# A change to a kernel

A Trainium2 kernel in raw Bass. Each change is traced through the code before it is run; then its result is given, and at the end why.

## The inputs

The reference program's inputs, by name, type and shape:

~~~text
x: float32 [4, 256, 256]
ctx_2048: float32 [4, 64, 256]
itok_BxS_0_1023: int32 [4, 256]
L0_xattn_ln_w: float32 [256]
L0_xattn_ln_b: float32 [256]
L0_xattn_wq: float32 [2048, 256]
L0_xattn_wq_scale: float32 []
L0_xattn_q_in_scale: float32 [256]
L0_xattn_wqx: float32 [2048, 256]
L0_xattn_wqx_scale: float32 []
L0_xattn_qx_in_scale: float32 [256]
L0_xattn_wk: float32 [1024, 256]
L0_xattn_wk_scale: float32 []
L0_xattn_k_in_scale: float32 [256]
L0_xattn_wv: float32 [1024, 256]
L0_xattn_wv_scale: float32 []
L0_xattn_v_in_scale: float32 [256]
L0_xattn_w_kv_x: float32 [2048, 256]
L0_xattn_qln_w: float32 [128]
L0_xattn_qln_b: float32 [128]
L0_xattn_kln_w: float32 [128]
L0_xattn_kln_b: float32 [128]
L0_xattn_qxln_w: float32 [128]
L0_xattn_qxln_b: float32 [128]
L0_xattn_kxln_w: float32 [128]
L0_xattn_kxln_b: float32 [128]
L0_xattn_wproj: float32 [256, 4096]
L0_xattn_proj_w_scale: float32 []
L0_xattn_proj_in_scale: float32 []
L0_xattn_proj_smooth: float32 [4096]
L0_ffn_gate_weight: float32 [32, 256]
L0_ffn_gate_up_proj: float32 [32, 192, 256]
L0_ffn_down_proj: float32 [32, 256, 96]
L0_ffn_similarity: float32 [32, 32]
L1_xattn_W_kvc: float32 [256, 64]
L1_xattn_W_dq: float32 [256, 96]
L1_xattn_W_uq: float32 [96, 2048]
L1_xattn_W_qr: float32 [96, 1024]
L1_xattn_W_uk: float32 [64, 2048]
L1_xattn_W_kr: float32 [64, 64]
L1_xattn_W_uv: float32 [64, 2048]
L1_xattn_W_o: float32 [2048, 256]
L1_ffn_wq_gate: int32 [704, 256]
L1_ffn_s_gate: float32 [704]
L1_ffn_wq_up: int32 [704, 256]
L1_ffn_s_up: float32 [704]
L1_ffn_wq_down: int32 [256, 704]
L1_ffn_s_down: float32 [256]
~~~

## The kernel

This version passes the check below. Parts that the changes do not touch are left out, as marked.

~~~python
from contextlib import ExitStack
import concourse.bass as bass
from concourse import mybir
import numpy as np
ALU = mybir.AluOpType
ACT = mybir.ActivationFunctionType
F32 = mybir.dt.float32
FR = mybir.dt.float32r
BF = mybir.dt.bfloat16
U16 = mybir.dt.uint16
U32 = mybir.dt.uint32
I32 = mybir.dt.int32
X = mybir.AxisListType.X
EPS = 1e-5
NEG = 1e30
STEPS = 16
# ... lines 17 to 28 left out
        self.sem = ctx.enter_context(nc.semaphore(name))
        self.at = {k: by * (i + 1) for i, k in enumerate(keys)}
class Once:
    def __init__(self, e, banks=None):
        self.e, self.banks, self.seen = e, banks, {}
    def wait_ge(self, sem, value):
        if self.seen.get(sem.name, 0) < value:
            self.e.wait_ge(sem, value)
            self.seen[sem.name] = value
    def filled(self, key):
        b, n = self.banks.ended[key]
        self.wait_ge(self.banks.full[b], n)
        return b
    def emptied(self, key):
        b, n = self.banks.at[key]
        self.wait_ge(self.banks.free[b], n)
class Steps:
    def __init__(self, sem):
        self.sem, self.n = sem, 0
    def up(self):
        self.n += 1
        return self.n
# ... lines 51 to 138 left out
FFN = [(j, h) for h in range(2) for j in range(6)]
# ... lines 140 to 195 left out
class Banks:
    def __init__(self, nc, ctx):
        self.full = [ctx.enter_context(nc.semaphore(f"full{b}")) for b in range(8)]
        self.free = [ctx.enter_context(nc.semaphore(f"free{b}")) for b in range(8)]
        self.n, self.m = [0] * 8, [0] * 8
        self.at, self.ended = {}, {}
    def fill(self, key, b, counted=True):
        self.n[b] += 1
        self.m[b] += counted
        self.at[key], self.ended[key] = (b, self.n[b]), (b, self.m[b])
    def ring(self, keys, banks, counted=True):
# ... lines 207 to 212 left out
def program(nc, A, out):
    ctx = ExitStack()
    with ctx:
        def sb(name, shape, dt, c=ctx):
            return c.enter_context(nc.sbuf_tensor(name, shape, dt))
        def sem(name):
            return ctx.enter_context(nc.semaphore(name))
        def count(name, keys, by=1):
            return Count(nc, ctx, name, keys, by)
        PS = ctx.enter_context(nc.psum_tensor("PS", [128, 8, 512], F32))
        xt = sb("xt", [128, 8, 256], F32)
        idf = sb("idf", [128, 128], F32)
        ctxT = sb("ctxT", [128, 2, 256], F32)
# ... lines 226 to 237 left out
        wkvc = sb("l_wkvc", [128, 2, 64], F32)
        wkr = sb("l_wkr", [64, 2, 128], F32)
        tb_ = sb("l_tb", [128, 512 + 128 + 64], F32)
        KA = sb("l_KA", [128, 256], F32)
        K2 = sb("l_K2", [128, 256], F32)
        kt = sb("l_kt", [128, 2, 256], F32)
        KZ = sb("l_KZ", [128, 4, 2, 64], F32)
        BDK = sb("l_BDK", [128, 4, 128], F32)
# ... lines 246 to 249 left out
        with c0:
# ... lines 251 to 281 left out
            kxT = sb("kxT", [128, 2, 256], F32, c0)
            sm = [sb(f"sm{i}", [128, 3, 8], F32, c0) for i in range(5)]
# ... lines 284 to 296 stand in the diff
        CB = [KM[:, z, :, :].rearrange("p a b -> p (a b)") for z in range(4)]
        share = nc.dram_tensor("share", (32, 1024), F32).ap()
        c1 = ExitStack()
        with c1:
            wuq = sb("l_wuq", [128, 16, 96], F32, c1)
            wuk = sb("l_wuk", [128, 16, 64], F32, c1)
# ... lines 303 to 325 left out
        c2 = ExitStack()
        with c2:
            fsc = sb("f_sc", [128, 12 + 256], F32, c2)
            seg = sb("l_seg", [128, 8], I32, c2)
            segf = sb("l_segf", [128, 8], F32, c2)
            mk = sb("l_mk", [128, 8, 64], F32, c2)
            x2T = sb("l_x2T", [128, 2, 1024], F32, c2)
# ... lines 333 to 339 stand in the diff
            fsg = [sb(f"f_sg{i}", [128, 512], F32, c2) for i in range(3)]
            fhh = [sb(f"f_hh{i}", [128, 512], FR, c2) for i in range(3)]
            fhl = [sb(f"f_hl{i}", [128, 512], FR, c2) for i in range(3)]
        flat = lambda t: t[:].rearrange("p a b -> p (a b)")
        pre = [prea[:, i, :] for i in range(14)]
# ... lines 345 to 349 left out
        fdh, fdl = (flat(xq[z])[:, 0:1536].rearrange("p (j n) -> p j n", j=6) for z in (2, 3))
# ... lines 351 to 354 left out
        B = Banks(nc, ctx)
        two = lambda s, k: [("values", s, k)] if k < 4 else [("values", s, k, 0), ("values", s, k, 1)]
# ... lines 357 to 372 left out
        B.ring(fills(moe_order, {
            "xs": lambda bb: [("xs", bb)], "absorb": lambda z: [("aw", z)] if z < 2 else [],
            "turn_oh": lambda: [("oh", 0), ("oh", 1)], "rows": lambda: [("rr", 0), ("rr", 1)],
            "turn_cw": lambda: [("cw", 0), ("cw", 1)]}), (6, 7, 5))
        B.ring([("aw", 2), ("aw", 3)], (6, 7))
        for bb in range(4):
# ... lines 379 to 388 stand in the diff
                B.fill(key, 6 + (key[0] == "lo" or key == ("ft", 3)))
            elif key[0] in ("fg", "fu"):
                B.fill(key, 2 * (FFN.index(key[1:]) % 2) + (key[0] == "fu"))
            else:
                B.fill(key, rest.index(key) % 6)
        for bb in range(4):
            B.fill(("y2", bb), 4 + bb, False)
        full, free = B.full, B.free
# ... lines 397 to 422 left out
        zeroed = sem("zeroed")
        turned_k = sem("turned_k")
        keys_in = sem("keys_in")
# ... lines 426 to 435 left out
        h_lo = count("h_lo", MOE)
        downed = count("downed", MOE)
# ... lines 438 to 444 stand in the diff
        xn_f = count("xn_f", range(4))
        ft_hi = count("ft_hi", range(4))
        f_hi = count("f_hi", FFN)
        f_low = count("f_low", FFN)
        downed_f = count("downed_f", FFN)
        done = count("done", range(4))
        ended = count("ended", (2, 3))
# ... lines 452 to 463 left out
        tb_in, q_in, r_in, router_in, sim_in = sem("tb_in"), sem("q_in"), sem("r_in"), sem("router_in"), sem("sim_in")
# ... lines 465 to 492 left out
        def tensor(e):
            w = Once(e)
            def fill(key):
                b, n = B.at[key]
                if n > 1:
                    w.wait_ge(free[b], n - 1)
                return b
            def emptied(key):
                b, n = B.at[key]
                w.wait_ge(free[b], n)
# ... lines 503 to 580 left out
            def turn(s, k):
# ... lines 582 to 590 left out
                else:
# ... lines 592 to 594 left out
                    t.then_inc(full[b], 1)
            def values(s, k):
                gp, bb = s // 4, s % 4
                if k < 4:
# ... lines 599 to 605 left out
                    t.then_inc(full[b], 1)
                else:
                    banks = [fill(("values", s, k, h)) for h in range(2)]
                    emptied(("turn", s, k))
                    emptied(("vx", gp))
                    for g in range(2):
                        for h, b in enumerate(banks):
                            rows = slice(64 * h, 64 * h + 64)
                            t = e.matmul(PS[:, b, g * 256:(g + 1) * 256], vx[rows, bb, g * 128:(g + 1) * 128],
                                         PT[(5 * s + k) % 4][rows, g, :], start=True, stop=True)
                            if g:
                                t.then_inc(full[b], 1)
            def project(s, p):
# ... lines 619 to 625 left out
                for c in range(2):
                    for j in (2 * p, 2 * p + 1):
                        for W in (PH, PL):
                            t = e.matmul(PS[:, b, c * 256:(c + 1) * 256], cat[:, j, c * 128:(c + 1) * 128], W[:, j, :],
                                         start=(j == 0 and W is PH and c == 0), stop=(j == 7 and W is PL),
                                         skip_group_check=True)
                t.then_inc(projected.sem, 1)
            def keys():
# ... lines 634 to 640 stand in the diff
                    for bb in range(4):
                        for k in range(2):
                            t = e.matmul(PS[o:o + 64, b, bb * 64:(bb + 1) * 64], ctxT[:, k, bb * 64:(bb + 1) * 64],
                                         wkvc[:, k, :], start=(k == 0), stop=(k == 1))
                t.then_inc(full[b], 1)
            def keys_r():
# ... lines 647 to 650 left out
                t.then_inc(full[b], 1)
# ... lines 652 to 656 left out
            def turn_rows(b, bb):
# ... lines 658 to 661 left out
                t.then_inc(full[b], 1)
            def front(W, h, gu, b):
# ... lines 664 to 669 left out
                t.then_inc(full[b], 1)
# ... lines 671 to 677 left out
            def logits(bb):
# ... lines 679 to 689 left out
                if bb == 3:
                    t.then_inc(full[b], 1)
# ... lines 692 to 694 left out
            attention_order(lambda kind, *a: attention[kind](*a))
            def absorb(z):
# ... lines 697 to 703 stand in the diff
                for z in range(2):
                    b = fill(("oh", z))
# ... lines 706 to 708 left out
                    t.then_inc(full[b], 1)
            def rows():
                w.wait_ge(sim_ready, 1)
                for z in range(2):
# ... lines 713 to 716 left out
                    t.then_inc(full[b], 1)
            def turn_cw():
                w.wait_ge(combined, 1)
                for z in range(2):
# ... lines 721 to 723 left out
                    t.then_inc(full[b], 1)
            def back(h, hh, hl, D, first, last, each=None):
                for cc in range(4):
                    ch = 4 * h + cc
                    for p, (a, wi) in enumerate(((hh, 0), (hh, 1), (hl, 0))):
                        t = e.matmul(PS[:, 4 + ch // 2, ch % 2 * 256:ch % 2 * 256 + 256], a[:, cc * 128:(cc + 1) * 128], D[wi],
                                     start=(first and p == 0 and ch % 2 == 0), stop=(last and p == 2), skip_group_check=True)
                    if each and cc % 2:
                        t.then_inc(each.sem, 1)
                return t
            def down(j, h):
# ... lines 735 to 741 left out
                back(h, mhh[n % 3], mhl[n % 3], dn_of(j), j == 0, j == 23).then_inc(downed.sem, 1)
            def outmix():
                w.wait_ge(wo_in, 32)
                for z in range(4):
# ... lines 746 to 761 stand in the diff
            def turn2(bb):
                b = fill(("lt", bb))
                w.wait_ge(xn_l.sem, xn_l.at[bb // 2])
                turn_rows(b, bb)
            def compress(bb):
                b = fill(("qc", bb))
                emptied(("lt", bb))
                for k in range(2):
                    t = e.matmul(PS[0:96, b, 0:256], wdq[:, k, :], x2T[:, k, bb * 256:(bb + 1) * 256], start=(k == 0), stop=(k == 1))
# ... lines 771 to 789 stand in the diff
                             KM[0:96, bb, 8 * z:8 * z + 8, :].rearrange("p h t -> p (h t)"), start=True, stop=False,
                             skip_group_check=True)
                    for p in range(4 * z, 4 * z + 4):
                        t = e.matmul(PS[:, b, p % 4 * 128:p % 4 * 128 + 128], QR[bb % 2][:, p, cc:cc + 128],
                                     KZ[:, bb, :, :].rearrange("p a t -> p (a t)"), start=False, stop=True,
                                     skip_group_check=True)
                    t.then_inc(full[b], 1)
            def turn_p(c):
                w.wait_ge(scaled_l.sem, scaled_l.at[c])
                for z in range(2):
# ... lines 800 to 802 left out
                    t.then_inc(full[b], 1)
            def values2(bb):
# ... lines 805 to 814 stand in the diff
                    emptied(("lv", bb, z))
                    emptied(("bp", z))
# ... lines 817 to 820 left out
                t.then_inc(full[b], 1)
            def f_turn(bb):
                b = fill(("ft", bb))
                w.wait_ge(xn_f.sem, xn_f.at[bb])
                turn_rows(b, bb)
            def f_front(j, h):
                w.wait_ge(f_lo.sem, f_lo.at[j])
# ... lines 828 to 834 stand in the diff
                n = FFN.index((j, h))
                if j == 0:
                    for bb in (2 * h, 2 * h + 1):
                        fill(("y2", bb))
# ... lines 839 to 848 stand in the diff
        def scalar(e):
            w = Once(e, B)
            ac = Steps(sem("scalar_steps"))
            def copy(dst, src):
                return e.activation(dst, src, ACT.Copy)
            for o, n in ((vec, "vec"), (sca, "sca"), (ln8, "ln8"), (smo, "smo")):
                e.dma_start(o[:], A[n]).then_inc(vec_in, 16)
            e.dma_start(idf[:], A["idf"]).then_inc(id_in, 16)
            e.dma_start(ctxT[:], A["ctxT"].rearrange("(k p) t -> p k t", p=128)).then_inc(ctx_in, 16)
            def load_w(gp, j):
                src, landed, value = staged(("w", gp, j))
                s, o = (0, 0, 1, 1, 2, 3)[j], slice(j * 256, (j + 1) * 256)
                scale = [vec[:, 4 + 2 * s + k:5 + 2 * s + k] for k in range(2)]
# ... lines 862 to 869 left out
                else:
# ... lines 871 to 874 left out
                    copy(WH[:, :, o], src[:]).then_inc(w_hi.sem, 1)
# ... lines 876 to 887 left out
            def div(n):
# ... lines 889 to 893 left out
                for i in (2 * z, 2 * z + 1):
                    for k in range(2):
                        o = (i % 2 * 2 + k) * 256
                        t = e.activation(yq[n][:, o:o + 256], PS[:, b, k * 256:(k + 1) * 256], ACT.Identity,
                                         scale=sw[:, i, k:k + 1], bias=sb_[:, i, k:k + 1])
# ... lines 899 to 935 left out
            def take_p2(s, j):
# ... lines 937 to 943 left out
                e.activation(dst[:, o:o + 2, :].rearrange("p a b -> p (a b)"), PS[:, b, :], ACT.Identity,
                             scale=ln8[:, v:v + 1], bias=ln8[:, v + 1:v + 2]).then_inc(free[b], 1)
            def exps(s, k):
                P_, m = P[k], sm[k]
                if k < 4:
# ... lines 949 to 952 left out
                    for c in range(2):
                        t = e.activation(P_[:, c, :], PS[:, b, c * 256:(c + 1) * 256], ACT.Exp,
                                         bias=m[:, 0, c:c + 1], accum_out=m[:, 1, c:c + 1])
# ... lines 956 to 967 left out
            def take_values(s, k):
                gp = s // 4
                w.wait_ge(prepared, 2)
                if k < 4:
# ... lines 972 to 976 left out
                    e.activation(yT[:, k, :], PS[:, b, 0:256], ACT.Copy,
                                 scale=ismo[:, 8 * gp + k:8 * gp + k + 1]).then_inc(free[b], 1)
                else:
                    for h in range(2):
# ... lines 981 to 983 left out
                        for g in range(2):
                            j = 4 + 2 * g + h
                            t = e.activation(yT[:, j, :], PS[:, b, g * 256:(g + 1) * 256], ACT.Copy,
                                             scale=ismo[:, 8 * gp + j:8 * gp + j + 1])
                        t.then_inc(free[b], 1)
            def load_p(gp, p):
                two = slice(2 * p, 2 * p + 2)
# ... lines 991 to 993 left out
                copy(PH[:, two, :].rearrange("p a b -> p (a b)"), pst[p]).then_inc(p_hi.sem, 1)
            def load_gu(j):
# ... lines 996 to 1003 left out
                copy(flat(WH)[:, o:o + 512], flat(src)).then_inc(gu_hi.sem, 1)
            def split_x(bb):
                b = w.filled(("xs", bb))
                w.filled(("p1", 3, 7, PARTS[-1]))
                copy(xq[0][:, :, bb * 256:(bb + 1) * 256],
                     PS[:, b, :].rearrange("p (k t) -> p k t", k=2)).then_inc(xs_hi.sem, 1)
# ... lines 1010 to 1020 stand in the diff
                copy(flat(kt), PS[:, b, :]).then_inc(free[b], 1)
# ... lines 1022 to 1029 stand in the diff
                e.activation(pre[2 * j + h], PS[:, b, :], ACT.Silu).then_inc(free[b], 1)
                b = w.filled(("u", j, h))
                if n > 3:
                    w.wait_ge(*multiplied(pairs[n - 2]))
                copy(up_of(n), PS[:, b, :]).then_inc(free[b], 1)
# ... lines 1035 to 1067 left out
            for n in range(len(units) + 5):
# ... lines 1069 to 1080 left out
                rows = (2 * ((s + 2) % 4), 2 * ((s + 2) % 4) + 1) if s + 2 < STEPS and k < 3 else ()
# ... lines 1082 to 1092 left out
                if s == 14 and k == 0:
                    w.wait_ge(gate_in, 16)
                    copy(flat(gh), gst[:]).then_inc(gate_hi, 1)
# ... lines 1096 to 1134 left out
                if s == 15 and k == 1:
                    load_gu(3)
# ... lines 1137 to 1143 stand in the diff
                w.wait_ge(weighed.sem, weighed.at[j, h])
                if n > 2:
                    w.wait_ge(downed.sem, downed.at[MOE[n - 3]])
                copy(mhh[n % 3][:], src).then_inc(h_hi.sem, 1)
            for n, (j, h) in enumerate(EARLY):
                early(j, h)
                if n == 1:
                    split_x(3)
                    w.emptied("lg")
                    e.activation(pr[:], pr[:], ACT.Exp).then_inc(exped_r, 1)
# ... lines 1154 to 1157 left out
                if n == 4:
                    for z in range(2):
                        b = w.filled(("oh", z))
                        copy(OT[:, 4 * z:4 * z + 4, :].rearrange("p a b -> p (a b)"), PS[:, b, :]).then_inc(free[b], 1)
# ... lines 1162 to 1168 left out
                if n == 13:
                    for z in range(2):
                        b = w.filled(("cw", z))
                        copy(cwT[:, z * 512:(z + 1) * 512], PS[0:32, b, :]).then_inc(free[b], 1)
            for n, (j, h) in enumerate(MOE):
                if j >= NPRE:
# ... lines 1175 to 1178 left out
                    e.activation(msg[n % 3][:], PS[:, b, :], ACT.Silu).then_inc(free[b], 1)
                if (j, h) == (NPRE + 2, 0):
                    w.wait_ge(weighed.sem, weighed.at[j, h])
                    e.dma_start(wuv, A["wuv"]).then_inc(wo_in, 16)
                    e.dma_start(wo, A["wo"]).then_inc(wo_in, 16)
# ... lines 1184 to 1190 stand in the diff
                    split_h(n - 1)
                if n == 2:
# ... lines 1193 to 1195 left out
            for z in range(4):
                b = w.filled(("bp", z))
                copy(Bp[:, 2 * z:2 * z + 2, :].rearrange("p a b -> p (a b)"), PS[:, b, :]).then_inc(free[b], 1)
# ... lines 1199 to 1205 stand in the diff
            def take_lt(bb):
                b = w.filled(("lt", bb))
                copy(x2T[:, :, bb * 256:(bb + 1) * 256], PS[:, b, :].rearrange("p (k t) -> p k t", k=2)).then_inc(free[b], 1)
            def take_qc(bb):
                b = w.filled(("qc", bb))
                copy(qcT[:, bb * 256:(bb + 1) * 256], PS[0:96, b, 0:256]).then_inc(free[b], 1)
            def exps2(c):
# ... lines 1213 to 1219 stand in the diff
                if c > 1:
                    w.filled(("lv", c // 2 - 1, 3))
                for z in range(2):
                    b = w.filled(("lp", c, z))
                    copy(PT1[:, 4 * z:4 * z + 4, c % 2 * 128:c % 2 * 128 + 128],
                         PS[:, b, :].rearrange("p (a t) -> p a t", a=4)).then_inc(free[b], 1)
            def take_lv(bb):
# ... lines 1227 to 1229 left out
                for z in range(4):
                    b = w.filled(("lv", bb, z))
                    copy(CT[:, 2 * z:2 * z + 2, :].rearrange("p a b -> p (a b)"), PS[:, b, :]).then_inc(free[b], 1)
            def split_f(bb):
# ... lines 1234 to 1257 stand in the diff
                if n < 8:
                    exps2(n)
# ... lines 1260 to 1273 left out
        def vector(e):
            w = Once(e, B)
            dv = Steps(sem("vector_start"))
            def rsqrt_begin(v, y, signal):
                e.tensor_scalar(v, v, EPS, None, ALU.add).then_inc(dv.sem, 1)
# ... lines 1279 to 1285 left out
                e.tensor_scalar(y.bitcast(I32), y.bitcast(I32), -1.0, float(0x5F3759DF), ALU.mult, ALU.add).then_inc(signal, 1)
# ... lines 1287 to 1516 left out
            def load_p(gp, p):
                w.wait_ge(p_hi.sem, p_hi.at[gp, p])
                two = slice(2 * p, 2 * p + 2)
# ... lines 1520 to 1759 left out
            def settle(h):
                for bb in (2 * h, 2 * h + 1):
                    xv = xt[:, 2 * bb:2 * bb + 2, :].rearrange("p a b -> p (a b)")
                    w.wait_ge(downed.sem, downed.at[23, h])
                    e.tensor_tensor(xv, PS[:, 4 + bb, :], xv, ALU.add).then_inc(free[4 + bb], 1)
# ... lines 1765 to 1794 left out
            e.tensor_tensor(dd, segf[:].unsqueeze(2).to_broadcast([128, 8, 64]),
                            tb_[:, 640:704].unsqueeze(1).to_broadcast([128, 8, 64]), ALU.subtract).then_inc(dv.sem, 1)
            w.wait_ge(dv.sem, dv.up())
            e.tensor_scalar(mk[:], dd, 0.0, None, ALU.is_ge).then_inc(dv.sem, 1)
            w.wait_ge(dv.sem, dv.up())
            e.scalar_tensor_tensor(mk[:], dd, 8.0, mk[:], ALU.is_le, ALU.mult).then_inc(dv.sem, 1)
# ... lines 1801 to 1812 stand in the diff
                w.wait_ge(masked, 1)
                if c > 1:
                    w.filled(("lp", c - 2, 1))
                for z in range(2):
                    b = w.filled(("ls", c, z))
                    e.scalar_tensor_tensor(S[i][:, z * 512:(z + 1) * 512].rearrange("p (h t) -> p h t", h=8),
                                           PS[:, b, :].rearrange("p (h t) -> p h t", h=8),
                                           float(1.0 / np.sqrt(np.float32(192.0))),
                                           mk[:, c, :].unsqueeze(1).to_broadcast([128, 8, 64]), ALU.mult, ALU.add).then_inc(free[b], 1)
                for z in range(2):
                    w.emptied(("ls", c, z))
                e.tensor_reduce(s16[i][:, 0, :], s3, X, ALU.max, negate=True).then_inc(maxed_l.sem, 1)
            def scale(c):
# ... lines 1826 to 1833 stand in the diff
                                ALU.mult).then_inc(scaled_l.sem, 1)
            def add_l(bb):
                xv = xt[:, 2 * bb:2 * bb + 2, :].rearrange("p a b -> p (a b)")
                b = w.filled(("lo", bb))
                e.tensor_tensor(xv, PS[:, b, :], xv, ALU.add).then_inc(free[b], 1)
# ... lines 1839 to 1841 left out
            def split_f(bb):
                b = B.at["ft", bb][0]
                cols = slice(bb * 256, (bb + 1) * 256)
                w.wait_ge(ft_hi.sem, ft_hi.at[bb])
                e.tensor_tensor(xq[1][:, :, cols], PS[:, b, :].rearrange("p (k t) -> p k t", k=2),
                                xq[0][:, :, cols].bitcast(F32), ALU.subtract).then_inc(free[b], 1)
            for part in range(2):
# ... lines 1849 to 1854 stand in the diff
                e.scalar_tensor_tensor(fsg[n % 3][:], PS[:, b, :], fsc[:, 6 + j:7 + j], fsg[n % 3][:],
# ... lines 1856 to 1864 stand in the diff
                    w.wait_ge(downed_f.sem, downed_f.at[5, 0])
                else:
                    w.wait_ge(ended.sem, ended.at[bb])
                e.tensor_tensor(xv, PS[:, 4 + bb, :], xv, ALU.add).then_inc(done.sem, 1)
# ... lines 1869 to 1897 left out
        def gpsimd(e):
# ... lines 1899 to 1953 left out
            def load_gu(j):
# ... lines 1955 to 1957 left out
                e.tensor_tensor(flat(WL)[:, o], flat(src), flat(WH)[:, o].bitcast(F32), ALU.subtract).then_inc(gu_lo_p.sem, 1)
            def load_dn(j):
# ... lines 1960 to 1968 left out
                e.tensor_tensor(lo, src, hi.bitcast(F32), ALU.subtract).then_inc(dn_lo.sem, 1)
            def load_p(gp, p):
                two = slice(2 * p, 2 * p + 2)
                w.wait_ge(p_hi.sem, p_hi.at[gp, p])
                e.tensor_tensor(PL[:, two, :].rearrange("p a b -> p (a b)"), pst[p],
                                PH[:, two, :].rearrange("p a b -> p (a b)").bitcast(F32), ALU.subtract).then_inc(p_lo_p.sem, 1)
# ... lines 1975 to 1978 left out
            norm_q(1)
            for s in range(STEPS + 1):
# ... lines 1981 to 1988 stand in the diff
                        w.emptied("kr")
                        for z in range(2):
                            v = kt[:, z, :].rearrange("p (a t) -> p a t", a=4)
                            t = e.tensor_tensor(v, v, tb_[:, 512 + 64 * z:576 + 64 * z].unsqueeze(1).to_broadcast([128, 4, 64]),
# ... lines 1993 to 1995 left out
                        e.tensor_tensor(K2[:], kt[:, 0, :], kt[:, 1, :], ALU.add).then_inc(turned_k, 1)
# ... lines 1997 to 2041 left out
            def load_f(j):
# ... lines 2043 to 2050 left out
                e.tensor_scalar(wf, wf.bitcast(I32), -128.0, 1.0, ALU.add, ALU.mult).then_inc(po.sem, 1)
                w.wait_ge(po.sem, po.up())
                if j > 5:
                    w.wait_ge(fsc_in, 16)
                    e.tensor_tensor(src[:], src[:], fsc[:, 12:268].unsqueeze(1).to_broadcast([128, 2, 256]), ALU.mult).then_inc(po.sem, 1)
                    w.wait_ge(po.sem, po.up())
                e.tensor_scalar(hi, wf, 1.0, 1.0, ALU.mult, ALU.mult).then_inc(po.sem, 1)
                w.wait_ge(po.sem, po.up())
                e.tensor_tensor(lo, wf, hi.bitcast(F32), ALU.subtract).then_inc(f_lo.sem, 1)
# ... lines 2060 to 2069 stand in the diff
            for part in range(2):
                add_q(0, part)
# ... lines 2072 to 2076 left out
        def sync(e):
# ... lines 2078 to 2099 left out
            def stage_p(gp, p):
                if gp:
                    w.wait_ge(p_lo.sem, p_lo.at[gp - 1, p])
                e.dma_start(pst[p], A["wproj"][gp, :, 2 * p:2 * p + 2, :].rearrange("p a b -> p (a b)")).then_inc(p_in[p], 16)
            def stage_dn(j):
                if j > 1:
                    w.wait_ge(dn_lo.sem, dn_lo.at[j - 2])
                e.dma_start(dst_[j % 2][:], A["wdn"][j]).then_inc(dst_in[j % 2], 16)
# ... lines 2108 to 2216 left out
def layout(v):
# ... lines 2218 to 2224 left out
    two = lambda a: a.reshape(2, 128).T
# ... lines 2226 to 2244 left out
    o["cst"] = f(np.tile(np.concatenate([np.arange(32), np.arange(4) - 8]).astype(np.float32)[None], (128, 1)))
    M = "L1_xattn_"
    kp = lambda a: a.reshape(2, 128, -1).transpose(1, 0, 2)
    o["wdq"] = f(kp(g[M + "W_dq"]))
    o["wkvc"] = f(kp(g[M + "W_kvc"]))
# ... lines 2250 to 2266 stand in the diff
    def wide(a):
# ... lines 2268 to 2274 stand in the diff
    sc[0, :704], sc[1, :704] = g[F + "s_gate"], g[F + "s_up"]
    o["fsc"] = f(np.concatenate([sc.reshape(12, 128).T, np.tile(g[F + "s_down"][None], (128, 1))], axis=1))
    return o
def kernel(**inputs):
# ... lines 2279 to 2282 left out
    A = {n: nc.dram_tensor(f"in_{n}", a.shape, mybir.dt.from_np(a.dtype), kind="ExternalInput").ap()
# ... lines 2284 to 2288 left out
~~~

## The check

Each version is built for the chip and then run in the instruction-level simulator with its race detector on. The run must end, and the outputs must be finite and agree with the reference within bounds. A version can fail by a data race, a semaphore race, a deadlock, NaN or inf, wrong values, a read of memory that it has not written, or a refusal by the build. The simulator fills memory that was never written with NaN and refuses most reads of bytes that still belong to an earlier tile.

## Change 1, to the kernel above

~~~diff
--- before.py
+++ after.py
@@ -284,13 +284,13 @@
             PT = [sb(f"PT{i}", [128, 2, 256], F32, c0) for i in range(4)]
             yT = sb("yT", [128, 8, 256], BF, c0)
             yq = [v.rearrange("p a b -> p (a b)") for v in [yT[:, 0:4, :], yT[:, 4:8, :]] * 3 + [yq2[:]] * 2]
-        AT = sb("l_AT", [64, 16, 96], F32)
+        AT = sb("l_AT", [128, 8, 96], F32)
         Bp = sb("l_Bp", [128, 8, 256], F32)
         KM = sb("l_KM", [128, 4, 16, 64], F32)
         prea = sb("m_pre", [128, 14, 512], F32)
         wo = prea[:, 0:8, :].rearrange("p a (b c) -> p (a b) c", b=2)
         wuv = prea[:, 8:10, :].rearrange("p a (b c) -> p (a b) c", b=8)
-        wqr, wrt = (prea[0:96, z:z + 2, :].rearrange("p a b -> p (a b)") for z in (10, 12))
+        wqr = prea[0:96, 10:12, :].rearrange("p a b -> p (a b)")
         QR = [prea[:, z:z + 4, :].rearrange("p a (b c) -> p (a b) c", b=2) for z in (0, 4)]
         OH = KM[:, 0:2, :, :].rearrange("p a b (x c) -> p (a b x) c", x=2)
         OT, RR = (KM[:, z, :, :].rearrange("p (a b) c -> p a (b c)", b=2) for z in (2, 3))
@@ -333,7 +333,7 @@
             PT1 = sb("l_PT1", [128, 8, 256], F32, c2)
             dd = PT1[:, 0:2, :].rearrange("p a (b c) -> p (a b) c", b=4)
             qcT = sb("l_qcT", [96, 1024], F32, c2)
-            tq = [prea[:, 8, :], prea[:, 9, :], sb("l_tq", [128, 512], F32, c2)[:]]
+            tqc, tqs = ([prea[:, z, :], prea[:, z + 1, :]] for z in (8, 12))
             S = [sb(f"l_S{i}", [128, 1024], F32, c2) for i in range(2)]
             s16 = [sb(f"l_s16{i}", [128, 2, 16], F32, c2) for i in range(2)]
             CT = x2T[:].rearrange("p k (a t) -> p (k a) t", t=256)
@@ -379,10 +379,10 @@
             B.fill(("y", bb), 4 + bb, False)
         late = fills(late_order, {
             "turn": lambda bb: [("lt", bb)], "compress": lambda bb: [("qc", bb)],
-            "queries": lambda bb, part: [("qr", bb, p) for p in range(4 * part, 4 * part + 4)],
+            "queries": lambda bb, part: [("qr", bb, u) for u in range(2 * part, 2 * part + 2)],
             "scores": lambda c: [("ls", c, 0), ("ls", c, 1)], "turn_p": lambda c: [("lp", c, 0), ("lp", c, 1)],
             "values": lambda bb: [("lv", bb, z) for z in range(4)], "project": lambda bb: [("lo", bb)],
-            "f_turn": lambda bb: [("ft", bb)], "f_front": lambda j, h: [("fg", j, h), ("fu", j, h)]})
+            "f_turn": lambda bb: [("ft", bb)], "f_front": lambda j, h: [("fg", j, h)] + ([("fu", j, h)] if j < 5 else [])})
         rest = [key for key in late if key[0] not in ("fg", "fu", "lo", "ft")]
         for key in late:
             if key[0] in ("lo", "ft"):
@@ -438,7 +438,9 @@
         xn_l = count("xn_l", range(2))
         f_lo = count("f_lo", range(9))
         masked = sem("masked")
-        added = count("added", [(bb, p) for bb in range(4) for p in range(8)])
+        added = count("added", [(bb, u) for bb in range(4) for u in range(4)])
+        swapped = count("swapped", range(4))
+        gated_5 = count("gated_5", range(2))
         maxed_l = count("maxed_l", range(8))
         exped_l = count("exped_l", range(8))
         scaled_l = count("scaled_l", range(8))
@@ -634,7 +636,8 @@
                 b = fill("kc")
                 w.wait_ge(tb_in, 64)
                 for k in range(2):
-                    t = e.matmul(PS[0:64, b, 0:256], wkvc[:, k, :], ctxT[:, k, :], start=(k == 0), stop=(k == 1))
+                    for o in (0, 64):
+                        t = e.matmul(PS[o:o + 64, b, 0:256], wkvc[:, k, :], ctxT[:, k, :], start=(k == 0), stop=(k == 1))
                 t.then_inc(full[b], 1)
                 b = fill("bk")
                 for o in (0, 64):
@@ -697,7 +700,8 @@
                 w.wait_ge(q_in, 32)
                 b = fill(("aw", z))
                 for h in range(4 * z, 4 * z + 4):
-                    t = e.matmul(PS[0:64, b, h % 4 * 96:h % 4 * 96 + 96], wuk[:, h, :], wuq[:, h, :], start=True, stop=True)
+                    o, i = 64 * (h % 2), h % 4 // 2 * 96
+                    t = e.matmul(PS[o:o + 64, b, i:i + 96], wuk[:, h, :], wuq[:, h, :], start=True, stop=True)
                 t.then_inc(full[b], 1)
             def turn_oh():
                 w.wait_ge(onehot, 1)
@@ -746,16 +750,21 @@
                     b = fill(("bp", z))
                     for o in range(2):
                         for p in (2 * z, 2 * z + 1):
-                            t = e.matmul(PS[64 * o:64 * o + 64, b, p % 2 * 256:p % 2 * 256 + 256], wuv[:, 2 * p + o, :],
-                                         wo[:, 2 * p + o, :], start=True, stop=True)
+                            h = 2 * p + (o ^ (z % 2))
+                            t = e.matmul(PS[64 * o:64 * o + 64, b, p % 2 * 256:p % 2 * 256 + 256], wuv[:, h, :],
+                                         wo[:, h, :], start=True, stop=True)
                     t.then_inc(full[b], 1)
             def keymix():
-                for z in range(8):
-                    b = fill(("km", z))
-                    emptied(("aw", z // 2))
-                    for h in (2 * z, 2 * z + 1):
-                        t = e.matmul(PS[0:96, b, h % 2 * 256:h % 2 * 256 + 256], AT[:, h, :], KA[0:64, :], start=True, stop=True)
-                    t.then_inc(full[b], 1)
+                for y in range(4):
+                    banks = [fill(("km", 2 * y + o)) for o in range(2)]
+                    emptied(("aw", y))
+                    for i in range(2):
+                        for o, b in enumerate(banks):
+                            rows = slice(64 * o, 64 * o + 64)
+                            t = e.matmul(PS[0:96, b, i * 256:(i + 1) * 256], AT[rows, 2 * y + i, :], KA[rows, :],
+                                         start=True, stop=True)
+                            if i:
+                                t.then_inc(full[b], 1)
             experts = {"early": early, "xs": xs, "logits": logits, "absorb": absorb, "turn_oh": turn_oh, "rows": rows,
                        "turn_cw": turn_cw, "gate_up": early, "down": down, "outmix": outmix, "keymix": keymix}
             moe_order(lambda kind, *a: experts[kind](*a))
@@ -771,19 +780,20 @@
                 t.then_inc(full[b], 1)
             def queries(bb, part):
                 emptied(("qc", bb))
-                w.wait_ge(r_in, 32)
-                for p in range(4 * part, 4 * part + 4):
-                    b = fill(("qr", bb, p))
-                    for z, W in enumerate((wqr, wrt)):
-                        t = e.matmul(PS[:, b, z * 256:(z + 1) * 256], W[:, p * 128:(p + 1) * 128],
+                w.wait_ge(r_in, 16)
+                for u in range(2 * part, 2 * part + 2):
+                    b = fill(("qr", bb, u))
+                    for i in range(2):
+                        p = 2 * u + i
+                        t = e.matmul(PS[:, b, i * 256:(i + 1) * 256], wqr[:, p * 128:(p + 1) * 128],
                                      qcT[:, bb * 256:(bb + 1) * 256], start=True, stop=True)
                     t.then_inc(full[b], 1)
             def scores2(c):
                 bb, cc = c // 2, c % 2 * 128
-                w.wait_ge(keys_in, 2)
+                w.wait_ge(keys_in, 4)
                 for z in range(8):
                     emptied(("km", z))
-                w.wait_ge(added.sem, added.at[bb, 7])
+                w.wait_ge(added.sem, added.at[bb, 3])
                 for z in range(2):
                     b = fill(("ls", c, z))
                     e.matmul(PS[:, b, :], qcT[:, c * 128:(c + 1) * 128],
@@ -805,10 +815,14 @@
                 for c in (2 * bb, 2 * bb + 1):
                     for z in range(2):
                         emptied(("lp", c, z))
-                for z in range(4):
-                    b = fill(("lv", bb, z))
-                    e.matmul(PS[:, b, :], BDK[:, bb, :], PT1[:, 2 * z:2 * z + 2, :].rearrange("p a b -> p (a b)"),
-                             start=True, stop=True).then_inc(full[b], 1)
+                for z in (0, 2):
+                    banks = [fill(("lv", bb, z + i)) for i in range(2)]
+                    for r, c, i in ((0, 0, 0), (64, 64, 0), (0, 64, 1), (64, 0, 1)):
+                        t = e.matmul(PS[c:c + 64, banks[i], :], BDK[r:r + 64, bb, c:c + 64],
+                                     PT1[r:r + 64, 2 * (z + i):2 * (z + i) + 2, :].rearrange("p a b -> p (a b)"),
+                                     start=True, stop=True)
+                        if r != i * 64:
+                            t.then_inc(full[banks[i]], 1)
             def project2(bb):
                 b = fill(("lo", bb))
                 for z in range(4):
@@ -828,7 +842,7 @@
                 for bb in (2 * h, 2 * h + 1):
                     emptied(("ft", bb))
                 W = [a[:, j, :].rearrange("p (g k m) -> p g k m", g=2, k=2) for a in (fh, fl)]
-                for gu in range(2):
+                for gu in range(2 if j < 5 else 1):
                     b = fill((("fg", "fu")[gu], j, h))
                     front(W, h, gu, b)
             def f_down(j, h):
@@ -839,10 +853,12 @@
                 w.wait_ge(f_hi.sem, f_hi.at[j, h])
                 w.wait_ge(f_low.sem, f_low.at[j, h])
                 w.wait_ge(f_lo.sem, f_lo.at[6 + j // 2])
+                rows = slice(0, 128 if j < 5 else 64)
+                hh, hl, D = fhh[n % 3][rows, :], fhl[n % 3][rows, :], (fdh[rows, j, :], fdl[rows, j, :])
                 if (j, h) == FFN[-1]:
-                    back(h, fhh[n % 3], fhl[n % 3], (fdh[:, j, :], fdl[:, j, :]), False, True, ended)
+                    back(h, hh, hl, D, False, True, ended)
                 else:
-                    back(h, fhh[n % 3], fhl[n % 3], (fdh[:, j, :], fdl[:, j, :]), j == 0, j == 5).then_inc(downed_f.sem, 1)
+                    back(h, hh, hl, D, j == 0, j == 5).then_inc(downed_f.sem, 1)
             late = {"turn": turn2, "compress": compress, "queries": queries, "scores": scores2, "turn_p": turn_p,
                     "values": values2, "project": project2, "f_turn": f_turn, "f_front": f_front, "f_down": f_down}
             late_order(lambda kind, *a: late[kind](*a))
@@ -1010,11 +1026,11 @@
             def take_keys():
                 w.wait_ge(p_lo_p.sem, p_lo_p.at[3, 2])
                 b = w.filled("kc")
-                copy(KA[0:64, :], PS[0:64, b, 0:256]).then_inc(free[b], 1)
+                copy(KA[:, :], PS[:, b, 0:256]).then_inc(free[b], 1)
                 b = w.filled("bk")
                 w.wait_ge(zeroed, 1)
                 for o in (0, 64):
-                    t = copy(BDK[o:o + 64, :, o:o + 64], PS[o:o + 64, b, 0:256].rearrange("p (a c) -> p a c", a=4))
+                    t = copy(BDK[:, :, o:o + 64], PS[:, b, 0:256].rearrange("p (a c) -> p a c", a=4))
                 t.then_inc(free[b], 1)
             def take_kr():
                 b = w.filled("kr")
@@ -1022,8 +1038,8 @@
             def place_keys():
                 w.wait_ge(turned_k, 1)
                 k23 = K2[:].rearrange("p (a t) -> p a t", a=4)
-                for o in (0, 64):
-                    copy(KZ[o:o + 64, :, o // 64, :], k23[o:o + 64]).then_inc(keys_in, 1)
+                for o in range(0, 128, 32):
+                    copy(KZ[o:o + 32, :, o // 32 % 2, :], k23[o:o + 32]).then_inc(keys_in, 1)
             def early(j, h):
                 n = pairs.index((j, h))
                 b = w.filled(("g", j, h))
@@ -1137,7 +1153,7 @@
             w.emptied(("o", STEPS - 1))
             def take_aw(z):
                 b = w.filled(("aw", z))
-                copy(AT[:, 4 * z:4 * z + 4, :], PS[0:64, b, 0:384].rearrange("p (h c) -> p h c", h=4)).then_inc(free[b], 1)
+                copy(AT[:, 2 * z:2 * z + 2, :], PS[:, b, 0:192].rearrange("p (h c) -> p h c", h=2)).then_inc(free[b], 1)
             def split_h(n):
                 j, h = MOE[n]
                 src = msg[n % 3][:] if j >= NPRE else pre[2 * j + h]
@@ -1184,7 +1200,6 @@
                 if (j, h) == (NPRE + 4, 0):
                     w.wait_ge(weighed.sem, weighed.at[j, h])
                     e.dma_start(wqr, A["wqr"]).then_inc(r_in, 16)
-                    e.dma_start(wrt, A["wrt"]).then_inc(r_in, 16)
                 if (j, h) in LATE_GU:
                     load_gu(LATE_GU[j, h])
                 if n > 2:
@@ -1199,7 +1214,8 @@
             w.wait_ge(weighed.sem, weighed.at[MOE[-1]])
             for z in range(8):
                 b = w.filled(("km", z))
-                copy(KM[0:96, :, 2 * z:2 * z + 2, :].rearrange("p b h t -> p h b t"),
+                h = z // 2 * 4 + z % 2
+                copy(KM[0:96, :, h:h + 3:2, :].rearrange("p b h t -> p h b t"),
                      PS[0:96, b, :].rearrange("p (h b t) -> p h b t", h=2, b=4)).then_inc(free[b], 1)
             w.wait_ge(downed.sem, downed.at[MOE[-1]])
             w.emptied(("y", 3))
@@ -1213,7 +1229,7 @@
                 w.wait_ge(maxed_l.sem, maxed_l.at[c])
                 for h in range(16):
                     s1 = S[c % 2][:, h * 64:(h + 1) * 64]
-                    t = e.activation(s1, s1, ACT.Exp, bias=s16[c % 2][:, 0, h:h + 1])
+                    t = e.activation(s1, s1, ACT.Exp, bias=s16[c % 2][:, 0, h:h + 1], accum_out=s16[c % 2][:, 1, h:h + 1])
                 t.then_inc(exped_l.sem, 1)
             def take_lp(c):
                 w.wait_ge(masked, 1)
@@ -1234,24 +1250,37 @@
                 b = w.filled(("ft", bb))
                 copy(xq[0][:, :, bb * 256:(bb + 1) * 256],
                      PS[:, b, :].rearrange("p (k t) -> p k t", k=2)).then_inc(ft_hi.sem, 1)
+            def swap_q(u):
+                b = w.filled(("qr", 0, u))
+                if u > 1:
+                    w.wait_ge(added.sem, added.at[0, u - 2])
+                e.activation(tqs[u % 2][0:64, :], PS[64:128, b, :], ACT.Copy, scale=-1.0)
+                copy(tqs[u % 2][64:128, :], PS[0:64, b, :]).then_inc(swapped.sem, 1)
             for a in (0, 2):
                 take_lt(a)
                 take_lt(a + 1)
                 take_qc(a)
                 take_qc(a + 1)
+                if a == 0:
+                    for u in range(4):
+                        swap_q(u)
             def gate_f(n):
                 j, h = FFN[n]
                 b = w.filled(("fg", j, h))
                 w.wait_ge(fsc_in, 16)
                 if n > 2:
                     w.wait_ge(downed_f.sem, downed_f.at[FFN[n - 3]])
+                if j == 5:
+                    e.activation(fsg[n % 3][0:64, :], PS[0:64, b, :], ACT.Silu, scale=fsc[0:64, 5:6]).then_inc(gated_5.sem, 1)
+                    return
                 e.activation(fsg[n % 3][:], PS[:, b, :], ACT.Silu, scale=fsc[:, j:j + 1]).then_inc(free[b], 1)
             def split_g(n):
                 j, h = FFN[n]
-                w.emptied(("fu", j, h))
+                rows = slice(0, 128 if j < 5 else 64)
+                w.emptied(("fu" if j < 5 else "fg", j, h))
                 if n > 2:
                     w.wait_ge(downed_f.sem, downed_f.at[FFN[n - 3]])
-                copy(fhh[n % 3][:], fsg[n % 3][:]).then_inc(f_hi.sem, 1)
+                copy(fhh[n % 3][rows, :], fsg[n % 3][rows, :]).then_inc(f_hi.sem, 1)
             for n in range(11):
                 if n % 2 and n > 2:
                     take_lv((n - 3) // 2)
@@ -1801,12 +1830,21 @@
             w.wait_ge(dv.sem, dv.up())
             e.tensor_scalar(mk[:], mk[:], NEG, -NEG, ALU.mult, ALU.add).then_inc(masked, 1)
             def turn_q(bb, part):
-                for p in range(4 * part, 4 * part + 4):
-                    n = 8 * bb + p
-                    b = w.filled(("qr", bb, p))
-                    if n > 2:
-                        w.wait_ge(added.sem, added.at[(n - 3) // 8, (n - 3) % 8])
-                    e.tensor_tensor(tq[n % 3], PS[:, b, :], tb_[:, 0:512], ALU.mult).then_inc(free[b], 1)
+                cos, sin = (tb_[:, z:z + 256].unsqueeze(1).to_broadcast([128, 2, 256]) for z in (0, 256))
+                for u in range(2 * part, 2 * part + 2):
+                    n = 4 * bb + u
+                    two = [v.rearrange("p (a t) -> p a t", a=2) for v in (tqc[n % 2], tqs[n % 2])]
+                    b = w.filled(("qr", bb, u))
+                    q = PS[:, b, :].rearrange("p (a t) -> p a t", a=2)
+                    if n > 1:
+                        w.wait_ge(added.sem, added.at[(n - 2) // 4, (n - 2) % 4])
+                    if bb == 0:
+                        w.wait_ge(swapped.sem, swapped.at[u])
+                        e.tensor_tensor(two[1], two[1], sin, ALU.mult)
+                    else:
+                        e.scalar_tensor_tensor(two[1][0:64], q[64:128], -1.0, sin[64:128], ALU.mult, ALU.mult)
+                        e.tensor_tensor(two[1][64:128], q[0:64], sin[0:64], ALU.mult)
+                    e.tensor_tensor(two[0], q, cos, ALU.mult).then_inc(free[b], 1)
             def soft(c):
                 i = c % 2
                 s3 = S[i][:].rearrange("p (h t) -> p h t", h=16)
@@ -1826,8 +1864,6 @@
                 i = c % 2
                 s3 = S[i][:].rearrange("p (h t) -> p h t", h=16)
                 w.wait_ge(exped_l.sem, exped_l.at[c])
-                e.tensor_reduce(s16[i][:, 1, :], s3, X, ALU.add).then_inc(dv.sem, 1)
-                w.wait_ge(dv.sem, dv.up())
                 e.reciprocal(s16[i][:, 1, :], s16[i][:, 1, :]).then_inc(dv.sem, 1)
                 w.wait_ge(dv.sem, dv.up())
                 e.tensor_tensor(s3, s3, s16[i][:, 1, :].unsqueeze(2).to_broadcast([128, 16, 64]),
@@ -1849,6 +1885,12 @@
                 turn_q(0, part)
             def gate_f(n):
                 j, h = FFN[n]
+                if j == 5:
+                    w.wait_ge(gated_5.sem, gated_5.at[h])
+                    b = w.filled(("fg", j, h))
+                    e.scalar_tensor_tensor(fsg[n % 3][0:64, :], PS[64:128, b, :], fsc[0:64, 11:12], fsg[n % 3][0:64, :],
+                                           ALU.mult, ALU.mult).then_inc(free[b], 1)
+                    return
                 w.emptied(("fg", j, h))
                 w.wait_ge(fsc_in, 16)
                 b = w.filled(("fu", j, h))
@@ -1856,9 +1898,11 @@
                                        ALU.mult, ALU.mult).then_inc(free[b], 1)
             def split_g(n):
                 j, h = FFN[n]
-                w.emptied(("fu", j, h))
+                rows = slice(0, 128 if j < 5 else 64)
+                w.emptied(("fu" if j < 5 else "fg", j, h))
                 w.wait_ge(f_hi.sem, f_hi.at[j, h])
-                e.tensor_tensor(fhl[n % 3][:], fsg[n % 3][:], fhh[n % 3][:].bitcast(F32), ALU.subtract).then_inc(f_low.sem, 1)
+                e.tensor_tensor(fhl[n % 3][rows, :], fsg[n % 3][rows, :], fhh[n % 3][rows, :].bitcast(F32),
+                                ALU.subtract).then_inc(f_low.sem, 1)
             def finish(bb):
                 xv = xt[:, 2 * bb:2 * bb + 2, :].rearrange("p a b -> p (a b)")
                 if bb < 2:
@@ -1981,8 +2025,7 @@
                 gp = s // 4
                 if s == 14:
                     w.wait_ge(p_lo.sem, p_lo.at[3, 1])
-                    e.memset(KZ[:], 0.0)
-                    e.memset(BDK[:], 0.0).then_inc(zeroed, 1)
+                    e.memset(KZ[:], 0.0).then_inc(zeroed, 1)
                 for k in range(5):
                     if s == 15 and k == 2:
                         w.wait_ge(tb_in, 64)
@@ -2060,10 +2103,10 @@
             def add_q(bb, part):
                 if bb > 1:
                     w.filled(("ls", 2 * bb - 3, 1))
-                for p in range(4 * part, 4 * part + 4):
-                    n = 8 * bb + p
-                    w.emptied(("qr", bb, p))
-                    e.tensor_tensor(QR[bb % 2][:, p, :], tq[n % 3][:, 0:256], tq[n % 3][:, 256:512],
+                for u in range(2 * part, 2 * part + 2):
+                    n = 4 * bb + u
+                    w.emptied(("qr", bb, u))
+                    e.tensor_tensor(QR[bb % 2][:, 2 * u:2 * u + 2, :].rearrange("p a b -> p (a b)"), tqc[n % 2], tqs[n % 2],
                                     ALU.add).then_inc(added.sem, 1)
             w.wait_ge(downed.sem, downed.at[MOE[-1]])
             w.filled(("bp", 3))
@@ -2250,17 +2293,15 @@
     hT = lambda a: a.reshape(-1, 16, 128).transpose(2, 1, 0)
     o["wuq"], o["wuk"], o["wuv"] = f(hT(g[M + "W_uq"])), f(hT(g[M + "W_uk"])), f(hT(g[M + "W_uv"]))
     o["wo"] = f(g[M + "W_o"].reshape(16, 128, 256).transpose(1, 0, 2))
-    o["wqr"] = f(g[M + "W_qr"].reshape(96, 1024))
-    o["wrt"] = f(g[M + "W_qr"].reshape(96, 16, 2, 32)[:, :, ::-1].reshape(96, 1024))
-    kr = g[M + "W_kr"]
-    krr = kr.reshape(64, 2, 32)[:, ::-1].reshape(64, 64)
-    o["wkr"] = f(np.stack([np.tile(kr, (1, 2)), np.tile(krr, (1, 2))], axis=1))
+    o["wqr"] = f(g[M + "W_qr"].reshape(96, 8, 2, 2, 32).transpose(0, 1, 3, 2, 4).reshape(96, 1024))
+    kr = np.repeat(g[M + "W_kr"].reshape(64, 2, 1, 32), 2, axis=2)
+    o["wkr"] = f(np.stack([kr.reshape(64, 128), kr[:, ::-1].reshape(64, 128)], axis=1))
     half = np.arange(32, dtype=np.float32)
     inv = (np.float32(1.0) / np.float32(10000.0) ** (half / np.float32(32))).astype(np.float32)
     ang = np.arange(256, dtype=np.float32)[:, None] * inv
     cos, sin = np.cos(ang).T, np.sin(ang).T
-    c4, s4 = np.tile(cos, (4, 1)), np.concatenate([-sin, sin, -sin, sin])
-    o["rope"] = f(np.concatenate([c4, s4, c4[:, :64], s4[:, :64],
+    c4, s4, sk = np.tile(cos, (4, 1)), np.tile(sin, (4, 1)), np.concatenate([-sin, -sin, sin, sin])
+    o["rope"] = f(np.concatenate([c4, s4, c4[:, :64], sk[:, :64],
                                   np.tile(np.arange(64, dtype=np.float32)[None], (128, 1))], axis=1).astype(np.float32))
     o["seg"] = f(g["itok_BxS_0_1023"].reshape(8, 128).T)
     F = "L1_ffn_"
@@ -2268,7 +2309,9 @@
         z = np.full((768, a.shape[1]), 128, a.dtype)
         z[:704] = a
         return z
-    gu = np.stack([wide(g[F + "wq_gate"]), wide(g[F + "wq_up"])]).reshape(2, 6, 128, 2, 128)
+    gu = np.stack([wide(g[F + "wq_gate"]), wide(g[F + "wq_up"])])
+    gu[0, 704:] = gu[1, 640:704]
+    gu = gu.reshape(2, 6, 128, 2, 128)
     o["fgu"] = f(gu.transpose(1, 4, 0, 3, 2).reshape(6, 128, 512))
     o["fdn"] = f(wide(g[F + "wq_down"].T).reshape(6, 128, 256).transpose(1, 0, 2).reshape(128, 1536))
     sc = np.zeros((2, 768), np.float32)
~~~

### Trace

1. Hunks in order.
- `AT` becomes [128, 8, 96]; `wrt` is dropped. `tq` becomes `tqc` (prea 8, 9) and `tqs` (prea 12, 13).
- `late` keys: four `qr` per bb, and `fu` only for j < 5.
- `added` gets 4 per bb; `swapped` and `gated_5` are new.
- `keys`: the kc product is written to both partition halves.
- `absorb`: odd heads go to partitions 64:128.
- `outmix`: the head is `2 * p + (o ^ (z % 2))`.
- `keymix`: two row halves, two banks.
- `queries`: two p per bank. `scores2`: `keys_in` 4, `added` index 3.
- `values2`: four 64x64 tiles over two banks.
- `f_front`, `f_down`: j = 5 is shrunk.
- Scalar: `take_keys`, `place_keys`, `take_aw`, km copy, `accum_out`, `swap_q`, `gate_f`, `split_g`.
- Vector: `turn_q`, `scale`, `gate_f`, `split_g`.
- Gpsimd: the BDK memset is gone; `add_q` handles pairs.
- Host: `wqr`, `wkr`, rope, fgu.

2. AT layout. `absorb` z=0: h=0 gives o=0, i=0; h=1 gives o=64, i=0; h=2 gives o=0, columns 96:192; h=3 gives o=64, columns 96:192. `take_aw` copies 192 columns into `AT[:, 2z:2z+2]`. `keymix` y=0, i=1, o=1 reads `AT[64:128, 1]`, which is head 3, into bank km 1. The copy for z=1 has h = 1 and slice 1:4:2, so heads 1 and 3. For z=7, h = 13 and slice 13:16:2 gives 13 and 15. The heads match. KA rows 64:128 come from the second kc matmul, and `copy(KA[:, :], PS[:, b, 0:256])` writes them.

3. kc has its two column halves interleaved over k: o=0 start, o=64 start, then both with `start=False`. Does the second start clear the first half's bits? The Trainium skill's PSUM page says the zero region is the bank times the written 32-partition quadrants; 0:64 and 64:128 are separate quadrants. The accumulation stands.

4. keymix concurrency: the row tiles 0 and 64 write different banks (`banks[o]`), and the increment sits on i=1, each bank's last matmul. The count is one per bank, as `filled` expects.

5. KZ and BDK. BDK is now written over all columns by two copies, o=0 and o=64, each [128, 4, 64], so no byte remains unwritten and the memset is not needed. `zeroed` still gets one increment, from the KZ memset. `place_keys` runs o = 0, 32, 64, 96 into slots 0, 1, 0, 1 and increments `keys_in` four times; `scores2` waits for 4. The host order of `wqr` (first halves of both heads, then second halves) agrees with slots 0, 1, 0, 1.

6. RoPE. The rotated half needs -x2·sin on rows 0:64 and x1·sin on rows 64:128. `swap_q` writes `tqs[0:64]` from PS[64:128] with scale -1 and `tqs[64:128]` from PS[0:64]; vector multiplies by sin. For bb > 0 the `scalar_tensor_tensor` does the same with -1.0, with only one PSUM input. Its sin slice starts at 64 but the other input is in PSUM, so two SBUF inputs in different quadrants do not arise. In `tensor_tensor(two[1], two[1], sin)` both start at 0. For keys, `sk` has -sin on the first 64 rows, with `kr[:, ::-1]` swapped. The signs hold.

7. Reuse of tqs: `swap_q(2)` waits `added.at[0, 0]`, gpsimd's read of `tqs[0]`. Vector n=2 waits `added.at[0, 0]` too. At bb=1, u=0 (n=4) it waits for (0, 2). Scalar and vector reads of a qr bank are separated by `swapped`. Whether `late_order` lets the tensor queue reach `queries(0)` before scalar's `take_lt(2)` is needed rests on left-out lines.

8. Softmax: 16 activations each write one column of `s16[:, 1, :]`; `exped_l` on the last lets `scale` begin with the reciprocal. The removed reduce took its own `dv.up()` wait with it, and the reciprocal keeps its own.

9. FFN j=5: rows 64:128 of the fg bank hold up 640:704, scale column 11. Scalar reads 0:64 and raises `gated_5`; vector waits, reads PS[64:128] and frees the bank. `split_g` waits `emptied(("fg", 5, h))`. `f_down` limits every operand to 64 rows. The padding rows are never used.

10. values2: which head lands where? i=0 puts rows 0:64 to 0:64 and 64:128 to 64:128. i=1 puts rows 0:64 to columns 64:128 and rows 64:128 to 0:64, swapped. z + i is odd exactly for i=1, and outmix swaps heads for odd z: z=1, o=0 uses h = 2p+1. The values agree.

11. values2 signalling. Lines: `for r, c, i in ((0, 0, 0), (64, 64, 0), (0, 64, 1), (64, 0, 1))` and `if r != i * 64: t.then_inc(full[banks[i]], 1)`. By hand:
- (0, 0, 0): 0 != 0 false, no increment.
- (64, 64, 0): 64 != 0 true, `full[banks[0]]` rises on bank 0's last tile.
- (0, 64, 1): 0 != 64 true, `full[banks[1]]` rises on bank 1's first tile.
- (64, 0, 1): 64 != 64 false, no increment; this tile writes `PS[0:64, banks[1], :]`.

The count is still one per bank, so nothing hangs. But the signal for bank 1 comes before its second writer.

12. Does another wait cover it? The reader is `take_lv`: `b = w.filled(("lv", bb, z))`, then `copy(CT[...], PS[:, b, :])` over all 128 partitions. For z=1 it waits only on `full[banks[1]]` at the count raised by the third matmul. The fourth matmul carries no semaphore, and the next signal in tensor order comes with a later operation: for z=1 the z=2 pair, which scalar waits on only after the z=1 copy. For z=3 it is later still. So scalar's read of partitions 0:64 and the fourth tile's write are unordered, in the same bank and quadrants. This repeats for every bb, z = 1 and 3. The PSUM page's rule that an engine-attached update fires on that instruction's completion covers the third matmul only.

13. Could the first pair also collide? Tiles (0,0) and (64,64) are different row tiles in one bank but in disjoint quadrants. The skill's PSUM page measures an error only within one bank and quadrant, while the vendor's text is stricter. This is a secondary doubt, and the same class.

14. Weighing: layouts, heads, signs and counts close. The late-order deadlock question is open but nothing printed supports it. The early increment on bank 1 is present on every schedule as an unordered write and read, so the race detector should report it before wrong values or stale data matter. Forecast: a data race on the odd `lv` banks between tensor and scalar.

Verdict before the run: it fails with a data race (chance of passing: 4 in 100).

### Result

The version failed with a data race.

~~~text
PsumBankConflict: PSUM bank conflict (core 0): Activation READ(PS) and the earlier PE WRITE(PS) both use PSUM bank 3, partitions 0-31, and nothing orders them: the earlier instruction is PE instruction #3594 and engine Activation is only synchronized with PE instructions through #3593.
Prior Instruction I-10062 :  PE Matmult out=[dt.float32@PS_set+1536:[[4096, 64], [1, 512]]] in=[dt.float32@l_PT1_set+131584:[[2048, 64], [1, 512]], dt.float32@l_BDK_set+32768:[[512, 64], [1, 64]]] start_tensor_calc=True stop_tensor_calc=True tile_size=(64, 64) tile_position=(64, 0) 
Current Instruction I-2151 : ACT Activation wait:S[full3]>=74 out=[dt.float32@l_x2T_set+512:[[2048, 128], [1, 512]]] in=[dt.float32@PS_set+1536:[[4096, 128], [1, 512]], 0, 1, 0] func=ActivationFunctionType.Copy  update:S[free3]++1
~~~

## Trying a fix

Steps 11 and 12 found it: PE #3594, at `tile_position=(64, 0)`, is `values2`'s fourth matmul into bank 3. Activation's wait `S[full3]>=74` is met by #3593, the third. Each bank must signal on its second tile, where `r` is 64 in both pairs.

~~~diff
--- before.py
+++ after.py
@@ -822,5 +822,5 @@
                                      PT1[r:r + 64, 2 * (z + i):2 * (z + i) + 2, :].rearrange("p a b -> p (a b)"),
                                      start=True, stop=True)
-                        if r != i * 64:
+                        if r:
                             t.then_inc(full[banks[i]], 1)
             def project2(bb):
~~~

Each `lv` bank still gets one increment, so no count moves, and it now rises on the second tile. `take_lv` is ordered after both writers, and the `filled` wait in front of the `PT1` copy also covers the fourth tile's read. The other new increments, in `keymix` and `queries`, already sit on last matmuls. The remaining risk is a hidden fault in the later projection or FFN code, but its layouts and counts close on the printed lines. Chance of passing: 90 in 100.

The patched version passed the check.

The run confirms that moving bank 1's increment to its second tile orders `take_lv` behind both writers; the patched version was not run on a chip. It cures the fault and keeps the four 64x64 tiles. One increment per bank remains, and the printed waits it lengthens, those on the odd `lv` banks in `take_lv` and `take_lp`, had ended too early, so it gives up nothing legitimate. No other printed place shows the slip.

## Why change 1 failed

The deciding rule is the check's own: two engines that use the same bank and partitions need an order between them. A matmul's increment vouches for that matmul and, as the Trainium skill's TensorE page says that matmuls complete in program order, for earlier ones, never for a later one. Before the change each `lv` bank had a single matmul, which carried its own increment.

On a chip. The PSUM page says a TensorE write overlapping a ScalarE read in one bank and quadrant raises `PSUM_COLLISION` and can return wrong data, so a chip can be harmed whenever the timing overlaps (not run).

The trace in hindsight. The forecast was right. Step 11 decided it by running the four tuples through the increment test, and step 12 tied the missing signal to `take_lv`; the message confirms both. Step 7 left the late-order deadlock open on left-out lines; the patched version changes only the increment test and passes, which settles that doubt for the simulator. Step 13's doubt, different row tiles in one bank but disjoint quadrants, concerns an arrangement that is still in the patched version, where the check did not object. It was not run on a chip, and the vendor's text quoted in the PSUM page is stricter than the measured rule.

To carry over. When a matmul is split into row and column tiles over several PSUM banks, list the tiles in issue order and check that the increment a reader waits for sits on the last tile written to that bank, or on a later matmul; a correct increment count does not show it.
